# A change to a kernel

A Trainium2 kernel in raw Bass. Each change is traced through the code before it is run; then its result is given, and at the end why.

## The inputs

From the reference program:

~~~python
kernel_name = 'mk_adj_preln_d2_adj_r2_5b7474'
_drawn_inputs = setup_inputs
def setup_inputs(seed: int=0):
    np.random.seed(seed)
    _w = jnp.asarray
    def _rec_inputs():
        import jax
        import jax.numpy as jnp
        _gk = jax.random.key(seed)
        x = -0.000929 + 1 * jax.random.normal(jax.random.fold_in(_gk, 1), (4096, 128), jnp.float32)
        _w = (1.0 + jnp.arange(4096, dtype=jnp.float32)) ** (-0.5)
        _w = _w / _w.mean()
        _pij = jnp.clip(0.000976562 * _w[:, None] * _w[None, :], 0.0, 1.0)
        _a = jax.random.uniform(jax.random.fold_in(_gk, 2), (4096, 4096)) < _pij
        adj = _a.astype(jnp.int32)
        return (x, adj)
    x, adj = _rec_inputs()
    def _L0_gnn_setup():
        import jax, jax.numpy as jnp
        import numpy as np
        NEG_INF = -9000000000000000.0
        ALPHA = 0.2
        key = jax.random.key(seed)
        k1, k2, k3, k4 = jax.random.split(key, 4)
        N, F_IN, H, D = (4096, 128, 4, 32)
        h = jax.random.normal(k1, (N, F_IN), dtype=jnp.float32)
        adj = jax.random.randint(k2, (N, N), 0, 2, dtype=jnp.int32)
        W = jax.random.normal(k3, (F_IN, H * D), dtype=jnp.float32) * (1.0 / np.sqrt(F_IN))
        a = jax.random.normal(k4, (1, H, 2 * D), dtype=jnp.float32)
        return {'h': h, 'adj': adj, 'W': W, 'a': a}
    _L0_gnn_all = _L0_gnn_setup()
    _L0_gnn_in = {k: v for k, v in _L0_gnn_all.items() if k in ('W', 'a')}
    del _L0_gnn_all
    def _L1_gnn_setup():
        import jax, jax.numpy as jnp
        import numpy as np
        from jax import lax
        N = 4096
        D = 128
        CHUNK = 128
        key = jax.random.key(seed)
        k1, k2 = jax.random.split(key)
        x = jax.random.normal(k1, (N, D), dtype=jnp.float32)
        adj = jax.random.randint(k2, (N, N), 0, 2, dtype=jnp.int32)
        return {'x': x, 'adj': adj}
    _L1_gnn_all = _L1_gnn_setup()
    _L1_gnn_in = {k: v for k, v in _L1_gnn_all.items() if k in ()}
    del _L1_gnn_all
    return {'x': x, 'adj': adj, 'L0_gnn_W': _L0_gnn_in['W'], 'L0_gnn_a': _L0_gnn_in['a']}
def setup_inputs(seed=0):
    import zlib
    import numpy as np
    out = dict(_drawn_inputs(seed))
    spreads = {}
    factors = {}
    for name, (base, spread) in spreads.items():
        noise = np.random.default_rng([zlib.crc32(name.encode()), seed]).standard_normal(out[name].shape)
        drawn = base * np.exp(spread * noise) if base else spread * noise
        out[name] = jnp.asarray(drawn.astype(out[name].dtype))
    for name, factor in factors.items():
        out[name] = (out[name] * factor).astype(out[name].dtype)
    return out
~~~

## The kernel

This version passes the check below. Parts that the changes do not touch are left out, as marked.

~~~python
import itertools
from contextlib import ExitStack
import concourse.bass as bass
from concourse import mybir
F32 = mybir.dt.float32
I32 = mybir.dt.int32
I16 = mybir.dt.int16
BF16 = mybir.dt.bfloat16
F16 = mybir.dt.float16
ALU = mybir.AluOpType
ACT = mybir.ActivationFunctionType
AX = mybir.AxisListType.X
P = 128
# ... lines 14 to 23 left out
def general_path(nc, x, adj, W, a, out):
    N, D = x.shape
    H = a.shape[1]
    HD = a.shape[2] // 2
    T = N // P
# ... lines 29 to 33 left out
    with ExitStack() as top:
        def sb(name, shape, dt=F32):
            return top.enter_context(nc.sbuf_tensor(name, shape, dt))
        ps = top.enter_context(nc.psum_tensor("ps", [P, 8, 512], F32))
# ... lines 38 to 42 left out
        xs = sb("xs", [P, T, D])
# ... lines 44 to 56 left out
        hp = sb("hp", [P, D])
        pooled = sb("pooled", [P, 8])
        def layernorm(tag, load_x):
            with ExitStack() as ctx:
# ... lines 61 to 69 left out
                def _(sp):
                    if load_x:
                        sp.dma_start(wx[:, 0:D], W).then_inc(w_in, 16)
                        sp.dma_start(abc[:, :], a.rearrange("o h k -> o (h k)").broadcast_to([P, 2 * D])).then_inc(w_in, 16)
                        sp.dma_start(xs[:, :, :], x_v).then_inc(x_in, 16)
# ... lines 75 to 162 left out
        def dense_attention():
            with ExitStack() as ctx:
# ... lines 165 to 178 left out
                def _(dve):
                    nc.vector.memset(hp[:, :], 0.0).then_inc(tile_done, 1)
                    dve.wait_ge(tile_done, 1)
                    with dve.Fori(0, T) as t:
# ... lines 183 to 186 left out
                        for h in range(H):
# ... lines 188 to 196 left out
                            ch.step(nc.vector.tensor_scalar(hp[:, h * HD:(h + 1) * HD], ps[:, 4, 0:HD], rinv[:, h:h + 1], None, ALU.mult))
                        xt = xs[:, bass.ds(t, 1), :].rearrange("p o d -> p (o d)")
                        nc.vector.tensor_scalar(u[:, 0:D], hp[:, :], 0.0, None, ALU.min).then_inc(elu_in, 1)
                        dve.wait_ge(elu_out, t + 1)
                        ch.step(nc.vector.scalar_tensor_tensor(out=u[:, 0:D], in0=hp[:, :], scalar=0.0, in1=u[:, D:2 * D], op0=ALU.max, op1=ALU.add))
                        ch.step(nc.vector.tensor_scalar(u[:, 0:D], u[:, 0:D], -1.0, None, ALU.add))
                        ch.step(nc.vector.tensor_scalar(hp[:, :], xt, 1.0, None, ALU.mult))
                        ch.step(nc.vector.tensor_tensor(hp[:, :], hp[:, :], u[:, 0:D], ALU.add))
                        nc.vector.tensor_scalar(xt, hp[:, :], 1.0, None, ALU.mult).then_inc(tile_done, 1)
                        dve.wait_ge(tile_done, t + 2)
                @block.scalar
                def _(act):
                    with act.Fori(0, T) as t:
                        for h in range(H):
                            act.wait_ge(e_ready, t * H + h + 1)
                            nc.scalar.activation(u[:, :], u[:, :], ACT.Exp, bias=nmax[:, h:h + 1],
# ... lines 213 to 218 left out
                        nc.scalar.activation(u[:, D:2 * D], u[:, 0:D], ACT.Exp).then_inc(elu_out, 1)
# ... lines 220 to 243 left out
        def dense_max():
            with ExitStack() as ctx:
# ... lines 246 to 253 left out
                def _(sp):
                    with sp.Fori(0, N // NB) as i:
                        for b in range(NB):
                            sp.wait_ge(copied, i * NB + NB)
                            sp.dma_start(tb[:, b, :].bitcast(I32), adj[bass.ds(i * NB + b, 1), :].broadcast_to([P, N])).then_inc(mask_in[b], 16)
# ... lines 259 to 262 left out
                def _(dve):
                    nc.vector.memset(pooled[:, 0:NB], 0.0).then_inc(copied, NB)
                    dve.wait_ge(copied, NB)
                    with dve.Fori(0, N // NB) as i:
                        for b in range(NB):
                            dve.wait_ge(mask_in[b], i * 16 + 16)
                            nc.vector.memset(pooled[:, NB:NB + 1], 0.0)
                            nc.vector.tensor_tensor_reduce(out=u[:, :], in0=hT[:, :], in1=tb[:, b, :].bitcast(I32), scale=1.0, scalar=0.0,
# ... lines 271 to 274 left out
                    for t in range(T):
                        dve.wait_ge(tr_done, t + 1)
                        nc.vector.tensor_tensor(hn[:, t, :], ps[:, t % 4, 0:D], xs[:, t, :], ALU.add).then_inc(summed, 1)
# ... lines 278 to 289 left out
def tile_rows(table, t0, t1):
    pieces = []
    for a, b, strided in ROW_GROUPS:
        lo, hi = max(a, t0), min(b, t1)
        if lo < hi:
            rows = table[a * P:b * P, :].rearrange("(p g) d -> p g d" if strided else "(g p) d -> p g d", p=P)
            pieces.append((slice(lo, hi), rows[:, lo - a:hi - a, :]))
    return pieces
def edge_batches(tiles):
# ... lines 299 to 302 left out
    hubs = [(0, r, 8, 32, 4, 3) for r in range(8)]
    cuts = [1, 2, 4, 7, 10, 16, 22, 28, tiles]
    return [hubs[0:4], hubs[4:8]] + [[unit(t) for t in range(a, b)] for a, b in zip(cuts, cuts[1:])]
# ... lines 306 to 309 left out
BITS = 8
BIG = 1e30
WORD = 2.0 ** -25
class Plan:
    def __init__(self, tiles):
        self.batches = edge_batches(tiles)
        self.units = [u for b in self.batches for u in b]
        self.n, self.nb = len(self.units), len(self.batches)
        self.unit0, self.size, self.at, self.block0, self.free_after = [], [], [], [], []
# ... lines 319 to 321 left out
        for k, batch in enumerate(self.batches):
            size = sum(u[5] for u in batch)
            self.unit0.append(un)
            un += len(batch)
            self.size.append(size)
            self.block0.append(n)
            offs = [sum(u[5] for u in batch[:j]) for j in range(len(batch))]
# ... lines 329 to 343 stand in the diff
            for u in batch:
                self.word_at.append(at)
                at += 8 * u[4]
            self.word_room = max(self.word_room, at)
        self.blocks = n
        self.last = [max(i for i in range(self.n) if self.units[i][0] == t) for t in range(tiles)]
        self.batch_of_unit = [k for k, b in enumerate(self.batches) for _ in b]
    def steps(self, k):
        u = self.batches[min(k, self.nb - 1)][0]
        return u[3] // sublist(u) - 1
    def wide(self, k):
        return self.batches[min(k, self.nb - 1)][0][3] + 7 + self.steps(k)
    def third(self, k, heads):
        batch = self.batches[k]
        return heads if batch[0][2] == 1 and self.size[k] * (self.wide(k) + heads) + len(batch) <= 512 else 0
    def whole(self, k):
        return [] if k == 0 or not 0 <= k < self.nb else [0, 1] if k == 1 else [k]
    def tiles(self, k):
        return sorted({u[0] for j in self.whole(k) for u in self.batches[j]})
def edge_path(nc, x, adj, W, a, out, top, missed):
    N, D = x.shape
    H = a.shape[1]
    HD = a.shape[2] // 2
    T = N // P
    WX = D + 2 * H
    C = N // BITS
    plan = Plan(T)
    RING = plan.ring
    NV, NB, NBT = plan.n, plan.blocks, plan.nb
# ... lines 373 to 378 left out
    ps = top.enter_context(nc.psum_tensor("psf", [P, 8, 512], F32))
# ... lines 380 to 382 left out
    xs = sb("xsf", [P, T, D])
    idx = sb("idx", [P, NB], I32)
# ... lines 385 to 388 left out
    adjt = sb("adjf", [P, NA, N // 2], I32)
    flags = adjt[:, :, :].rearrange("p a n -> p (a n)").bitcast(BF16)[:, 0:NB * P]
    keep_table = nc.dram_tensor("keep_table", [NB, P], BF16).ap()
    def edge_attention():
      with ExitStack() as ctx:
        def sbl(name, shape, dt=F32):
            return ctx.enter_context(nc.sbuf_tensor(name, shape, dt))
        def sem(name):
            return ctx.enter_context(nc.semaphore(name))
        U = max(len(b) for b in plan.batches)
        XW = max(len(b) * (plan.wide(k) + plan.third(k, H)) for k, b in enumerate(plan.batches))
        SK = max(sum(u[5] for u in b) * b[0][3] for b in plan.batches)
        UK = max(len(b) * b[0][3] for b in plan.batches)
        SIZE = max(plan.size)
# ... lines 403 to 405 left out
        near = sbl("near", [P, SIZE * P], F16)
# ... lines 407 to 413 left out
        packw = sbl("packw", [P, BITS, P], F16)
# ... lines 415 to 418 left out
        maskk = sbl("maskk", [P, BITS], I32)
        qpos = sbl("qpos", [P, MAXB])
        rown = sbl("rown", [P, 1])
        X = sbl("X", [P, 2, XW])
        Xb = sbl("Xb", [P, 2, XW], BF16)
        s3 = sbl("s3", [P, 3, T, H], BF16)
# ... lines 425 to 431 stand in the diff
        part = sbl("part", [P, max(len(b) * b[0][4] for b in plan.batches)])
        place = sbl("place", [P, max(plan.size[k] * max(1, plan.steps(k)) for k in range(plan.nb))])
        slot_q = sbl("slot_q", [P, SIZE])
        eq = sbl("eq", [P, 2, SK], BF16)
        sq = sbl("sq", [P, RING, H])
        jq = sbl("jq", [P, 3, SIZE])
        e = sbl("e", [P, 24, H])
        SCANNED = max(plan.size[2:])
        HALO = 32
        LINE = P + 2 * HALO
        assert max(b[0][3] for b in plan.batches[2:]) <= HALO and SCANNED * H <= P
# ... lines 443 to 445 left out
        upto = sbl("upto", [SCANNED * H, LINE])
        mline = sbl("mline", [SCANNED * H, LINE])
# ... lines 448 to 454 stand in the diff
        mrem = sbl("mrem", [P, U, H])
        m3 = sbl("m3", [P, 2, U, 3, H], BF16)
# ... lines 457 to 460 left out
        ag = sbl("ag", [P, 2, U, D + H])
        den = sbl("den", [P, U, H])
# ... lines 463 to 469 stand in the diff
        agg = sbl("agg", [P, T, 2])
        veps = sbl("veps", [P, T])
# ... lines 472 to 499 left out
        hp_ready, ex_ready, var1_ready, rstd1_ready = sem("hp_ready"), sem("ex_ready"), sem("var1_ready"), sem("rstd1_ready")
        h1_ready, h1_stored = sem("h1_ready"), sem("h1_stored")
# ... lines 502 to 504 left out
        for k in range(NBT):
            oq_n.append(oq_n[-1] + -(-plan.size[k] // 8) + (k >= 2))
        gat_need, tot = [], [0, 0]
        for k in range(NBT):
            tot[k % 2] += 16 * plan.size[k]
            gat_need.append(tot[k % 2])
        NWH = sum(len(tile_rows(wh_table, t, t + 4)) for t in range(0, T, 4))
        POINTS = 4
        FLAGS = [(0, plan.block0[NBT - 2]), (plan.block0[NBT - 2], NB)]
        POOL_LN = T // 8 - 1
        NCONST = 1 + BITS + 8 + 1
        TAKE = [1, 4, 4, 3, 3, 4, 4, 4]
        TAKE += [T - 1 - sum(TAKE)]
        def taken(k, j):
            if k < 0:
                return plan.last[0] + 1
            part = (TAKE[k] * (j + 1) // POINTS if k else TAKE[0] if j >= 0 else 0) if k < len(TAKE) else 0
            tiles = sum(TAKE[:k]) + part
# ... lines 523 to 528 stand in the diff
        @block.sync
        def _(sp):
            sp.dma_start(wx[:, 0:D], W).then_inc(w_in, 16)
# ... lines 532 to 538 left out
            for c in range(4):
                for ts, rows in tile_rows(x, c * T // 4, (c + 1) * T // 4):
                    sp.dma_start(xs[:, ts, :], rows).then_inc(x_in[c], 16)
# ... lines 542 to 546 left out
            line = keep_table.rearrange("(o n) e -> o (n e)", o=1)
            loads = 0
            for f, (lo, hi) in enumerate(FLAGS):
# ... lines 550 to 552 left out
                for c in range(lo, hi, 30):
                    d = min(c + 30, hi)
                    sp.dma_start(flags[:, c * P:d * P], line[:, c * P:d * P].broadcast_to([P, (d - c) * P])).then_inc(flags_in, 16)
# ... lines 556 to 558 left out
        def _(pool):
# ... lines 560 to 564 left out
            for k in range(BITS):
# ... lines 566 to 587 left out
            for c in range(4):
                g = slice(c * T // 4, (c + 1) * T // 4)
                pool.wait_ge(var0_ready, c + 1)
                for t in range(c * T // 4, c * T // 4 + POOL_LN):
                    last = nc.gpsimd.tensor_scalar(hn[:, t, :], xs[:, t, :], agg[:, t, 0:1], 0.0, ALU.subtract, ALU.max)
                last.then_inc(c0_pool, 1)
                nc.gpsimd.tensor_tensor(rstd[:, g], veps[:, g], half[:, g], ALU.pow).then_inc(rstd0_ready, 1)
            for g in range(1, T // 4):
                pool.wait_ge(whx_ready, 4 * g + 4)
                nc.gpsimd.tensor_tensor(whsum, whx[:, 0:4, 0:D] if g == 1 else whsum, whx[:, 4 * g:4 * g + 4, 0:D], ALU.add
                                        ).then_inc(summed, 1)
# ... lines 599 to 607 stand in the diff
                if k < NBT:
                    pool.wait_ge(idx_ready, k + 1)
                    if plan.free_after[k] >= 0:
# ... lines 611 to 617 stand in the diff
                        if b == 12 and 2 < k < NBT - 1:
                            pool.wait_ge(sel_done, k + 2)
                        if b == 12 and k == NBT - 1:
# ... lines 621 to 625 left out
        def _(act):
# ... lines 627 to 657 left out
                    summed_to += 1
                    sum_words(summed_to)
            def diagonals(k):
# ... lines 661 to 669 stand in the diff
                    at, B = plan.off[k][u] * P, plan.batches[k][u][5]
                    act.wait_ge(mid_ready, k + 1)
                    if k:
                        act.wait_ge(r_ready, plan.unit0[k])
                    nc.scalar.activation(near[:, at:at + B * P], iota2[:, 0:B * P], ACT.Abs, bias=mid[:, u:u + 1],
                                         scale=per_n[:, u:u + 1]).then_inc(near_ready, 1)
            def one_hots(k):
                for j in range(0, plan.size[k], 8):
                    nb = min(8, plan.size[k] - j)
# ... lines 679 to 681 left out
                    nc.scalar.copy(OQ[:, plan.at[k] + j:plan.at[k] + j + nb, :],
                                   ps[:, 5 - 2 * ((oq_n[k] + j // 8) % 2), :].bitcast(BF16)[:, 0:nb * P].rearrange("p (b q) -> p b q", q=P)
                                   ).then_inc(oq_ready, 1)
            def stops_out(k):
                if k >= 2:
                    n, R = oq_n[k + 1] - 1, plan.size[k] * H
# ... lines 688 to 693 left out
            def exponentials(k):
                for j in plan.whole(k):
                    act.wait_ge(d_ready, j + 1)
                    bl = slice(plan.at[j], plan.at[j] + plan.size[j])
                    nc.scalar.activation(G[:, bl, D:D + H], dq[:, bl, :], ACT.Exp).then_inc(p_ready, 1)
            def elus(k):
# ... lines 700 to 706 stand in the diff
                    if k - 2 >= 1:
                        act.wait_ge(hp_ready, k - 2)
                    nc.scalar.copy(ag[:, k % 2, j, :], ps[:, 6 + t % 2, 0:D + H]).then_inc(ag_ready, 1)
            def h1_out(f):
                tl = plan.tiles(f)
                if tl:
                    act.wait_ge(rstd1_ready, f)
# ... lines 714 to 720 stand in the diff
                        if f == NBT - 1:
                            if j < len(tl) // 2:
                                act.wait_ge(above_mean, j + 1)
                                nc.scalar.activation(rows_h[:, j, :], rows_h[:, j, :], ACT.Copy, scale=rstd[:, t:t + 1]).then_inc(last_h1_ready, 1)
                        else:
                            nc.scalar.activation(rows_h[:, j, :], xs[:, t, :], ACT.Relu, bias=bias[:, t:t + 1],
                                                 scale=rstd[:, t:t + 1]).then_inc(h1_ready, 1)
                    if f == NBT - 1:
                        act.wait_ge(last_h1_ready, len(tl))
                    else:
                        act.wait_ge(h1_ready, tl[-1] + 1)
                    (_, rows), = tile_rows(h1_table, tl[0], tl[-1] + 1)
                    act.dma_start(rows, rows_h).then_inc(h1_stored, 16)
            sum_words_to(words_done(-1, POINTS - 1))
            for k in range(NBT + 1):
                if k in (NBT - 1, NBT):
                    f = k - NBT + 1
                    act.wait_ge(keep_turned, f + 1)
                    nb = FLAGS[f][1] - FLAGS[f][0]
# ... lines 740 to 746 stand in the diff
                    exponentials(k - 2)
                if k < NBT:
                    one_hots(k)
                sum_words_to(words_done(k, 1))
                if k == 1:
                    act.wait_ge(wh_stored, 16 * NWH)
                    act.wait_ge(mean_done, 1)
                    nc.scalar.copy(mwh[:, 0:D], ps[:, 7, 0:D]).then_inc(mean_ready, 1)
# ... lines 755 to 765 stand in the diff
            sums_out(NBT - 1, slice(0, 2))
            elus(NBT - 2)
            sums_out(NBT - 1, slice(2, None))
            h1_out(NBT - 3)
            elus(NBT - 1)
            h1_out(NBT - 2)
            h1_out(NBT - 1)
            act.wait_ge(h1_stored, 16 * (NBT - 1))
        @block.tensor
        def _(pe):
            def pack(t):
# ... lines 777 to 779 left out
                for k in range(BITS):
# ... lines 781 to 793 left out
            for g in range(T // 4 + 1):
# ... lines 795 to 812 left out
                if g == 2:
                    pe.wait_ge(consts, NCONST)
                    pe.wait_ge(packw_ready, BITS + 1)
# ... lines 816 to 819 left out
            def pack_to(last):
                nonlocal packs
                while packs < last:
                    packs += 1
                    pack(packs)
            def offsets(k):
                nu, K = len(plan.batches[k]), plan.batches[k][0][3]
                pe.wait_ge(x_ready, k + 1)
                if k:
                    pe.wait_ge(sel_read, k)
                Xk = X[:, k % 2, 0:nu * plan.wide(k)].rearrange("p (u w) -> p u w", u=nu)
                nc.tensor.matmul(ps[:, 2, 512 - nu:512], tri[:, :], Xk[:, :, K + 1], start=True, stop=True).then_inc(off_done, 1)
            def max_back(k):
                if 2 <= k < NBT:
                    R = plan.size[k] * H
                    pe.wait_ge(mline_ready, k - 1)
                    nc.tensor.transpose(ps[:, 4, 3 * P:3 * P + R], mline[0:R, HALO:HALO + P], ident[0:R, 0:R]).then_inc(mline_done, 1)
                elif plan.whole(k):
                    pe.wait_ge(max_ready, k)
                    nblk = 0
                    for j in plan.whole(k):
                        for u, unit in enumerate(plan.batches[j]):
# ... lines 842 to 847 left out
            def select(k):
                W_, two = plan.wide(k), plan.third(k, H)
                WT = W_ + two
                pe.wait_ge(xb_ready, k + 1)
                for u, unit in enumerate(plan.batches[k]):
# ... lines 853 to 867 left out
            def turn(k):
                for j in range(0, plan.size[k], 8):
# ... lines 870 to 872 left out
                    for b in range(j, min(j + 8, plan.size[k])):
# ... lines 874 to 881 left out
            def end_lines(k):
                if k >= 2:
                    n, S = oq_n[k + 1] - 1, plan.size[k]
# ... lines 885 to 890 left out
            def score_lines(k):
                S = plan.size[k]
                pe.wait_ge(lr_ready, k - 1)
                to_lines(ps[0:S * H, 4, 0:3 * P], ee[:, k % 2, :, :], S, ident).then_inc(lines_done, 1)
            def scores_by_row(j):
                if j >= 2:
                    return score_lines(j)
                Kj = plan.batches[j][0][3]
                pe.wait_ge(e2_ready, j + 1)
                pe.wait_ge(oq_ready, oq_n[j + 1])
                for u, unit in enumerate(plan.batches[j]):
                    for b in range(unit[5]):
                        o = plan.off[j][u] + b
                        last = nc.tensor.matmul(ps[:, 4, u * Kj * H:(u + 1) * Kj * H], OQ[:, plan.at[j] + o, :],
                                                E2[:, o * Kj * H:(o + 1) * Kj * H], start=(b == 0), stop=(b == unit[5] - 1))
                last.then_inc(rowe_done, 1)
            def aggregate(k, part=slice(None)):
                tl = plan.tiles(k)
                if tl:
                    pe.wait_ge(oq_ready, oq_n[k] + -(-plan.size[k] // 8))
                for t in tl[part]:
                    pe.wait_ge(g_ready, t + 1)
                    if t >= 2:
                        pe.wait_ge(ag_ready, t - 1)
                    blocks = [plan.at[j] + plan.off[j][u] + b for j in plan.whole(k)
                              for u, unit in enumerate(plan.batches[j]) if unit[0] == t for b in range(unit[5])]
                    for n, b in enumerate(blocks):
                        nc.tensor.matmul(ps[:, 6 + t % 2, 0:D + H], OQ[:, b, :], G[:, b, 0:D + H], start=(n == 0), stop=False)
                    if t == 0:
# ... lines 920 to 926 stand in the diff
                pe.wait_ge(keep_ready, f + 1)
                pe.wait_ge(words_summed, T - 1)
                nc.tensor.transpose(ps[0:hi - lo, 0, :].bitcast(BF16)[:, f * P:(f + 1) * P], keep[:, lo:hi], identb[:, :]).then_inc(keep_turned, 1)
# ... lines 930 to 943 stand in the diff
                    means()
                pack_to(words_free(k, 0))
                pack_to(words_free(k, 1))
                if k == NBT:
                    aggregate(k - 2, slice(0, 3))
                    scores_by_row(k - 1)
                    aggregate(k - 2, slice(3, 5))
# ... lines 951 to 962 stand in the diff
            step = ch.step
            V = nc.vector
# ... lines 965 to 970 left out
            def apart(ins):
                n = mark(ins)
                yield
                need(n)
            def together(*stages):
                stages = list(stages)
                while stages:
                    stages = [st for st in stages if next(st, True) is None]
# ... lines 979 to 981 left out
            for k in range(BITS):
# ... lines 983 to 994 left out
            for c in range(4):
                dve.wait_ge(x_in[c], 16 * len(tile_rows(x, c * T // 4, (c + 1) * T // 4)))
                ts = range(c * T // 4, (c + 1) * T // 4)
                for t in ts:
                    n = mark(V.bn_stats(stats[:, t % 8, :], xs[:, t, :]))
# ... lines 1000 to 1005 left out
                for t in ts[POOL_LN:]:
                    last = V.tensor_scalar(hn[:, t, :], xs[:, t, :], agg[:, t, 0:1], 0.0, ALU.subtract, ALU.max)
# ... lines 1008 to 1022 left out
            def extract(k):
# ... lines 1024 to 1047 left out
                yield from apart(V.tensor_scalar(wi[:, 0:nu * K].rearrange("p (u k) -> p u k", u=nu), src, 1.0 / WORD, None, ALU.mult))
                cnd = cand[:, 0:nu * K * BITS]
                yield from apart(V.tensor_tensor(cnd.rearrange("p (k b) -> p k b", b=BITS), spread(wi[:, 0:nu * K], nu * K, BITS),
                                     maskk[:, :].rearrange("p (o k) -> p o k", o=1).broadcast_to([P, nu * K, BITS]), ALU.bitwise_and))
# ... lines 1052 to 1056 left out
                for q in range(0, M, 8):
                    for u, m in lists:
                        n = mark(V.max(Xk[:, u, m + q:m + q + 8], cnd[:, (u * K + m) * BITS:(u * K + m + M) * BITS]))
                    if q + 8 < M:
                        for i, (u, m) in enumerate(lists):
                            yield
                            need(n - len(lists) + 1 + i)
                            c = slice((u * K + m) * BITS, (u * K + m + M) * BITS)
# ... lines 1065 to 1070 left out
                yield from apart(V.tensor_scalar(vk, Xk[:, :, 0:K], float(C), None, ALU.is_ge))
                mark(V.tensor_copy(Xk[:, :, K + 2], rown[:, :].broadcast_to([P, nu])))
                if steps:
                    cg = part[:, 0:nu * (steps + 1)].rearrange("p (u g) -> p u g", u=nu)
                    yield from apart(V.tensor_reduce(cg, vk.rearrange("p u (g m) -> p u g m", m=M), AX, ALU.add))
# ... lines 1076 to 1079 left out
            def rows_of_edges(k):
                batch = plan.batches[k]
                nu, K = len(batch), batch[0][3]
                wide, two = plan.wide(k), plan.third(k, H)
# ... lines 1084 to 1109 left out
                if plan.free_after[k] >= 0:
                    dve.wait_ge(agg_done, plan.tiles(plan.free_after[k])[-1] + 1)
                yield
                need(n)
                yield from apart(V.tensor_copy(Xh[0][:, :, 0:own], Xk[:, :, 0:own]))
                V.tensor_tensor(Xh[1][:, :, 0:own], Xk[:, :, 0:own], Xh[0][:, :, 0:own], ALU.subtract).then_inc(xb_ready, 1)
                for us in ([range(nu)] if nu < 3 else [range(0, nu // 2), range(nu // 2, nu)]):
# ... lines 1117 to 1120 left out
                    V.tensor_scalar(Rm[:, plan.at[k] + B0:plan.at[k] + B1, :].rearrange("p b q -> p (b q)"), near[:, B0 * P:B1 * P], 1.0, None,
                                    ALU.is_lt).then_inc(r_ready, len(us))
            def edges(k):
# ... lines 1124 to 1129 left out
                two = plan.third(k, H)
# ... lines 1131 to 1150 left out
                pr = prod[:, 0:S * K].rearrange("p (b k) -> p b k", b=S)
                slot = kq[:, bl]
                if steps:
                    yield from apart(V.tensor_tensor(place[:, 0:S], sel[:, :, K + 3], kq[:, bl], ALU.add))
                    yield from apart(V.scalar_tensor_tensor(out=place[:, 0:S], in0=place[:, 0:S], scalar=float(sublist(batch[0])), in1=place[:, 0:S],
                                                            op0=ALU.is_ge, op1=ALU.mult))
                    slot = slot_q[:, 0:S]
                    yield from apart(V.tensor_tensor(slot, kq[:, bl], place[:, 0:S], ALU.max))
                yield from apart(V.tensor_tensor(eqk, slots[:, 0:K].rearrange("p (o k) -> p o k", o=1).broadcast_to([P, S, K]),
# ... lines 1160 to 1163 left out
                yield from apart(V.tensor_reduce(jq[:, 0, 0:S], pr, AX, ALU.add))
                n = mark(V.tensor_scalar(high[:, bl].bitcast(I32), jq[:, 0, 0:S].bitcast(I32), 255 << 23, None, ALU.bitwise_and))
                m = mark(V.tensor_scalar(jq[:, 1, 0:S].bitcast(I32), jq[:, 0, 0:S].bitcast(I32), 23, 9,
# ... lines 1167 to 1169 left out
                yield from apart(V.scalar_tensor_tensor(out=jq[:, 2, 0:S], in0=jq[:, 0, 0:S], scalar=-float((127 + 9) * C),
                                                        in1=high[:, bl], op0=ALU.add, op1=ALU.subtract))
                need(m)
                V.scalar_tensor_tensor(out=idx[:, bl], in0=jq[:, 1, 0:S].bitcast(I32), scalar=float((127 + 9) * C),
                                       in1=jq[:, 2, 0:S], op0=ALU.max, op1=ALU.add).then_inc(idx_ready, 1)
            def line_ends(k):
                S = plan.size[k]
# ... lines 1177 to 1180 left out
            def scores(k):
                K, S = plan.batches[k][0][3], plan.size[k]
                at = slice(plan.at[k], plan.at[k] + S)
                dve.wait_ge(gathered[k % 2], gat_need[k])
                if k >= 2:
                    ek = ee[:, k % 2, 1:1 + S, :]
                    yield from apart(V.tensor_tensor(ek, sq[:, at, :], G[:, at, D:D + H], ALU.add))
                    V.scalar_tensor_tensor(out=ek, in0=ek, scalar=ALPHA, in1=ek, op0=ALU.mult, op1=ALU.max).then_inc(lr_ready, 1)
                    return
                yield from apart(V.tensor_tensor(e[:, at, :], sq[:, at, :], G[:, at, D:D + H], ALU.add))
                yield from apart(V.scalar_tensor_tensor(out=e[:, at, :], in0=e[:, at, :], scalar=ALPHA, in1=e[:, at, :], op0=ALU.mult, op1=ALU.max))
                eqk = eq[:, k % 2, 0:S * K].rearrange("p (b k o) -> p b k o", b=S, o=1).broadcast_to([P, S, K, H])
                ek = e[:, at, :].rearrange("p b (o h) -> p b o h", o=1).broadcast_to([P, S, K, H])
                V.tensor_tensor(E2[:, 0:S * K * H].rearrange("p (b k h) -> p b k h", b=S, k=K), eqk, ek, ALU.mult
                                ).then_inc(e2_ready, 1)
            def maxima(k):
                tl = plan.tiles(k)
# ... lines 1198 to 1201 left out
                if k >= 2:
                    R = plan.size[k] * H
                    dve.wait_ge(oq_ready, oq_n[k + 1])
                    dve.wait_ge(lines_done, k - 1)
                    yield from apart(V.tensor_tensor_scan(upto[0:R, :], stops[0:R, k % 2, 0:LINE], ps[0:R, 4, P - HALO:2 * P + HALO], -BIG, ALU.add, ALU.max))
# ... lines 1207 to 1213 left out
                yield from apart(V.tensor_scalar(vk, vk, -1.0, BIG, ALU.add, ALU.mult))
                dve.wait_ge(rowe_done, k + 1)
                emk = em[:, 0:nu * K, :]
                yield from apart(V.tensor_tensor(emk, ps[:, 4, 0:nu * K * H].rearrange("p (k h) -> p k h", h=H), spread(vk, nu * K, H), ALU.add))
                o = mv[:, 4 * k:4 * k + nu, :] if k < 2 else mrow[:, 0:nu, :]
                yield from apart(V.tensor_reduce(o, emk.rearrange("p (u k) h -> p u h k", u=nu), AX, ALU.max))
                if k == 0:
                    return
                if k == 1:
                    nu = 1
                    yield from apart(V.tensor_reduce(mrow[:, 0, :], mv[:, :, :].rearrange("p v h -> p h v"), AX, ALU.max))
                mr, mm, m_ = mrow[:, 0:nu, :], mrem[:, 0:nu, :], m3[:, (k + 1) % 2, 0:nu, :, :]
                yield from apart(V.tensor_copy(m_[:, :, 0, :], mr))
                yield from apart(V.tensor_tensor(mm, mr, m_[:, :, 0, :], ALU.subtract))
                yield from apart(V.tensor_copy(m_[:, :, 1, :], mm))
                V.tensor_tensor(m_[:, :, 2, :], mm, m_[:, :, 1, :], ALU.subtract).then_inc(max_ready, 1)
            def less_max(k):
                if k >= 2:
                    S = plan.size[k]
# ... lines 1233 to 1239 left out
                for j in plan.whole(k):
                    S = plan.size[j]
                    at = slice(plan.at[j], plan.at[j] + S)
                    mb_ = ps[:, 4, n0 * 12:(n0 + S) * 12].rearrange("p (b a h) -> p b h a", b=S, a=3)
                    yield from apart(V.tensor_reduce(dq[:, at, :], mb_, AX, ALU.add))
                    yield from apart(V.tensor_tensor(dq[:, at, :], e[:, at, :], dq[:, at, :], ALU.subtract))
                    V.tensor_scalar(dq[:, at, :], dq[:, at, :], 0.0, None, ALU.min).then_inc(d_ready, 1)
                    n0 += S
            def distances_to_max(k):
                yield from maxima(k)
                if plan.whole(k):
                    yield
                    yield from less_max(k)
            def weigh(k):
                for j in plan.whole(k):
                    dve.wait_ge(p_ready, j + 1)
                    for u, unit in enumerate(plan.batches[j]):
# ... lines 1257 to 1259 left out
                        last = V.tensor_tensor(g, g, G[:, bl, D:D + H].rearrange("p b (h o) -> p b h o", o=1).broadcast_to(
# ... lines 1261 to 1264 left out
            def finish(k, lo=0, hi=None):
                tl = plan.tiles(k)
                hi = hi or len(tl)
                nt = hi - lo
                g = slice(tl[lo], tl[hi - 1] + 1)
                sums_k, hp_k = ag[:, k % 2, lo:hi, :], hp[:, lo:hi, :]
                dve.wait_ge(ag_ready, tl[hi - 1] + 1)
                yield from apart(V.reciprocal(den[:, lo:hi, :], sums_k[:, :, D:D + H]))
                scaled = V.tensor_tensor(hp_k.rearrange("p t (h d) -> p t h d", h=H),
                                         sums_k[:, :, 0:D].rearrange("p t (h d) -> p t h d", h=H),
                                         den[:, lo:hi, :].rearrange("p t (h o) -> p t h o", o=1).broadcast_to([P, nt, H, HD]),
                                         ALU.mult)
                if hi == len(tl):
                    scaled.then_inc(hp_ready, 1)
                    dve.wait_ge(hp_ready, k)
                else:
                    yield from apart(scaled)
                yield from apart(V.scalar_tensor_tensor(out=xs[:, g, :].rearrange("p t d -> p (t d)"), in0=hp_k.rearrange("p t d -> p (t d)"), scalar=0.0,
                                                        in1=xs[:, g, :].rearrange("p t d -> p (t d)"), op0=ALU.max, op1=ALU.add))
            def finish_rest(k):
                tl = plan.tiles(k)
                nt = len(tl)
# ... lines 1287 to 1293 stand in the diff
                yield
                need(n)
                for t in tl:
                    n = mark(V.bn_aggr(agg[:, t, :], stats[:, t % 8, :]))
                yield
                need(n)
                V.tensor_scalar(veps[:, g], agg[:, g, 1], EPS, None, ALU.add).then_inc(var1_ready, 1)
                V.tensor_scalar(bias[:, g], agg[:, g, 0], -1.0, None, ALU.mult).then_inc(var1_ready, 1)
            def split_scores():
                dve.wait_ge(whx_ready, T)
                s_all = whx[:, :, D + H:D + 2 * H]
                E3 = E2[:, 0:T * H].rearrange("p (t h) -> p t h", h=H)
# ... lines 1306 to 1310 left out
            def split_mean():
                dve.wait_ge(mean_ready, 2)
                step(V.tensor_copy(mwh3[:, 0, :], mwh[:, :]))
                step(V.tensor_tensor(mwh[:, :], mwh[:, :], mwh3[:, 0, :], ALU.subtract))
                step(V.tensor_copy(mwh3[:, 1, :], mwh[:, :]))
                V.tensor_tensor(mwh3[:, 2, :], mwh[:, :], mwh3[:, 1, :], ALU.subtract).then_inc(mean_split, 1)
            def when(there, stage, k):
                return [stage(k)] if there else []
# ... lines 1319 to 1325 stand in the diff
                        together(finish(k - 3, 0, 3))
                    together(*when(k - 2 < NBT, less_max, k - 2))
                    together(*when(k - 2 < NBT, weigh, k - 2))
# ... lines 1329 to 1340 stand in the diff
                together(*when(k - 2 > 1, weigh, k - 2))
                together(*when(new, edges, k))
                if 2 <= k < NBT:
                    line_ends(k)
                together(*when(0 <= k - 2 < 2, maxima, k - 2))
                if k in (NBT - 3, NBT - 1):
                    lo, hi = FLAGS[0 if k == NBT - 3 else 1]
# ... lines 1348 to 1356 stand in the diff
                V.tensor_scalar(last_h1[:, j, :], xs[:, t, :], agg[:, t, 0:1], 0.0, ALU.subtract, ALU.max).then_inc(above_mean, 1)
            dve.wait_ge(above_mean, len(tl))
            dve.wait_ge(rstd1_ready, NBT - 1)
            for j, t in enumerate(tl[len(tl) // 2:], len(tl) // 2):
# ... lines 1361 to 1374 left out
    def edge_max():
      with ExitStack() as ctx:
        def sbl(name, shape, dt=F32):
            return ctx.enter_context(nc.sbuf_tensor(name, shape, dt))
# ... lines 1379 to 1385 left out
        SIZES += [1] * (NB - sum(SIZES))
        GROUPS = [(sum(SIZES[:g]), w) for g, w in enumerate(SIZES)]
        assert sum(SIZES) == NB and max(SIZES) == Q and NEAR <= NG
        GROUP_OF = [g for g, w in enumerate(SIZES) for _ in range(w)]
# ... lines 1390 to 1408 left out
        def _(pool):
            for g, (n0, w) in enumerate(GROUPS):
# ... lines 1411 to 1416 left out
        def _(act):
            for g, (n0, w) in enumerate(GROUPS):
                act.wait_ge(back_done, g + 1)
                if g >= 3:
                    act.wait_ge(pool_done, ends_to(sum(GROUPS[g - 3]) - 1))
                nc.scalar.copy(Sb[:, g % 3, 0:w * P], ps[:, BACK[g % 3], 0:w * P]).then_inc(sb_ready, 1)
        @block.tensor
        def _(pe):
            pe.wait_ge(ones_ready, 1)
            nc.tensor.matmul(ps[:, 6, 0:3], onesf[:, :], missed[:, 0:3], start=True, stop=True).then_inc(miss_done, 1)
            for step in range(len(GROUPS) + 2):
                if step < len(GROUPS):
                    g, (n0, w) = step, GROUPS[step]
                    pe.wait_ge(found[g % NG], 16 * sum(SIZES[g % NG:g + 1:NG]))
# ... lines 1431 to 1457 left out
        def _(dve):
# ... lines 1459 to 1466 left out
            ch.step(V.tensor_copy(missed[:, 3:4].bitcast(I32), missed[:, 2:3]))
            def row_maxima(m):
# ... lines 1469 to 1472 left out
                if F > 1:
                    if r == 0:
                        last = V.tensor_copy(pl[:, 0, :], o)
                    else:
                        last = V.tensor_tensor(pl[:, 0, :], pl[:, 0, :], o, ALU.max)
                    last.then_inc(pool_used, 1)
                    dve.wait_ge(pool_used, i + 1)
                    if r == F - 1:
                        V.scalar_tensor_tensor(out=rows_out[:, t, :], in0=pl[:, 0, :], scalar=-1.0, in1=xs[:, t, :],
                                               op0=ALU.add, op1=ALU.add).then_inc(out_ready, 1)
                else:
                    V.scalar_tensor_tensor(out=rows_out[:, t, :], in0=o, scalar=-1.0, in1=xs[:, t, :],
                                           op0=ALU.add, op1=ALU.add).then_inc(pool_used, 1)
            for step in range(len(GROUPS) + 2):
                if step < len(GROUPS):
# ... lines 1488 to 1496 left out
                    if g >= 3:
                        dve.wait_ge(pool_done, ends_to(sum(GROUPS[g - 3]) - 1))
# ... lines 1499 to 1518 left out
def gnn_kernel(nc, x, adj, W, a, out):
    with ExitStack() as kept:
        missed = kept.enter_context(nc.sbuf_tensor("missed", [P, 4], F32))
        with ExitStack() as top:
            edge_path(nc, x, adj, W, a, out, top, missed)
        gap = nc.values_load(missed[0:1, 3:4].bitcast(I32), min_val=0, max_val=1 << 24)
# ... lines 1525 to 1528 left out
def kernel(**inputs):
# ... lines 1530 to 1535 left out
    for name in _INS:
        a = _np.ascontiguousarray(inputs[name])
        arrays[f"in_{name}_dram"] = a
        args.append(nc.dram_tensor(f"in_{name}_dram", a.shape, _mybir.dt.from_np(a.dtype), kind="ExternalInput").ap())
    for i, (shape, dtype) in enumerate(_OUTS):
        dt = _mybir.dt.from_np(_np.dtype(dtype))
        args.append(nc.dram_tensor(f"out_{i}_dram", shape, dt, kind="ExternalOutput").ap())
# ... lines 1543 to 1546 left out
~~~

## The check

Each version is built for the chip and then run in the instruction-level simulator with its race detector on. The run must end, and the outputs must be finite and agree with the reference within bounds. A version can fail by a data race, a semaphore race, a deadlock, NaN or inf, wrong values, a read of memory that it has not written, or a refusal by the build. The simulator fills memory that was never written with NaN and refuses most reads of bytes that still belong to an earlier tile.

## Change 1, to the kernel above

~~~diff
--- before.py
+++ after.py
@@ -329,15 +329,12 @@
             self.off.append(offs)
             self.unit_block0 += [n + o for o in offs]
             n += size
-        users = [[0, 1]] + [[k] for k in range(2, self.nb)]
-        room = [max(sum(self.size[k] for k in u) for u in users[s::3]) for s in range(3)]
-        for i, user in enumerate(users):
-            at = sum(room[:i % 3])
-            for k in user:
-                self.at.append(at)
-                at += self.size[k]
-                self.free_after.append(users[i - 3][-1] if i >= 3 else -1)
-        self.ring = sum(room)
+        hubs, gap = self.size[0] + self.size[1], self.size[2] + self.size[3]
+        third = hubs + gap + self.size[4] - self.size[7]
+        self.at = [0, self.size[0], hubs, hubs + self.size[2], hubs + gap, 0, max(self.size[5:]), third, 0, max(self.size[5:])]
+        self.free_after = [-1, -1, -1, -1, -1, 1, 3, 4, 5, 6]
+        self.ring = hubs + gap + self.size[4]
+        assert self.nb == 10 and self.at[6] + self.size[6] <= third and self.at[8] + self.size[8] <= self.at[6]
         self.word_at, self.word_room = [], 0
         for k, batch in enumerate(self.batches):
             at = 0 if k == self.nb - 1 else self.word_room
@@ -425,7 +422,8 @@
         s3b = sbl("s3b", [P, U, H], BF16)
         wd = sbl("wd", [P, plan.word_room])
         wi = sbl("wi", [P, UK], I32)
-        cand = sbl("cand", [P, UK * BITS], I32)
+        assert SIZE * P >= 2 * UK * BITS
+        cand = near[:, :].bitcast(I32)[:, 0:UK * BITS]
         valid = sbl("valid", [P, 3, UK])
         mid = sbl("mid", [P, U])
         per_n = sbl("per_n", [P, U])
@@ -448,7 +446,7 @@
         dq = sbl("dq", [P, RING, H])
         E2 = sbl("E2", [P, SK * H])
         em = sbl("em", [P, UK, H])
-        prod = E2[:, 0:SK]
+        prod = em[:, :, :].rearrange("p k h -> p (k h)")[:, 0:SK]
         wsel = sbl("wsel", [P, max(len(b) * b[0][3] for b in plan.batches if 8 * b[0][4] > b[0][3])])
         mv = sbl("mv", [P, 8, H])
         mrow = sbl("mrow", [P, U, H])
@@ -463,7 +461,6 @@
         hp = sbl("hp_f", [P, U, D])
         ex = sbl("ex", [P, U, D])
         dnone = sbl("dnone", [P, U, P], BF16)
-        h1b = sbl("h1b", [P, U, D])
         mwh = sbl("mwh", [P, D + H])
         mwh3 = sbl("mwh3", [P, 3, D + H], BF16)
         stats = sbl("stats", [P, 8, 6])
@@ -523,6 +520,13 @@
             return plan.last[min(tiles, T - 1)] + 1
         def words_done(k, j):
             return max([t for t in range(T) if plan.last[t] < taken(k, j)], default=-1)
+        def ex_of(k):
+            n = len(plan.tiles(k))
+            if k == 1:
+                return ex[:, U - n:U, :]
+            if k == NBT - 2:
+                return E2[:, U * D:(U + n) * D].rearrange("p (t d) -> p t d", d=D)
+            return ex[:, 0:n, :]
         def words_free(k, j):
             return min(words_done(k, j) + 2, T - 1)
         assert all(taken(k, POINTS - 1) >= plan.unit0[k + 1] + len(plan.batches[k + 1]) for k in range(NBT - 1))
@@ -599,9 +603,9 @@
                 pool.wait_ge(summed, g)
             pool.wait_ge(wh_stored, 16 * NWH)
             for k in range(NBT + 3):
-                tl = plan.tiles(k - 3)
-                if tl:
-                    pool.wait_ge(var1_ready, 2 * (k - 3))
+                for j in (1, 2) if k == 5 else (k - 3,) if k > 5 else ():
+                    tl = plan.tiles(j)
+                    pool.wait_ge(var1_ready, 2 * j)
                     g = slice(tl[0], tl[-1] + 1)
                     ch.step(nc.gpsimd.tensor_tensor(rstd[:, g], veps[:, g], half[:, g], ALU.pow))
                     nc.gpsimd.tensor_tensor(bias[:, g], bias[:, g], rstd[:, g], ALU.mult).then_inc(rstd1_ready, 1)
@@ -611,7 +615,7 @@
                         pool.wait_ge(agg_done, plan.tiles(plan.free_after[k])[-1] + 1)
                     for b in range(plan.size[k]):
                         n = plan.block0[k] + b
-                        if b == (7, 8, 9)[min(k, 2)] and 1 <= k <= 2 or b == 7 and 2 < k < NBT - 1:
+                        if b == 8 and k == 1 or b == 9 and k == 2 or b == 7 and 2 < k < NBT - 1:
                             pool.wait_ge(off_done, k + 2)
                         if b == 7 and k == NBT - 1:
                             pool.wait_ge(lines_done, k - 2)
@@ -661,9 +665,9 @@
                 tl = plan.tiles(k)
                 if tl:
                     act.wait_ge(none_ready, k)
-                    if k > 1:
+                    if k > 2:
                         act.wait_ge(agg_done, tl[0])
-                for j, t in enumerate(tl):
+                for j, t in enumerate(tl, k == 2):
                     nc.scalar.activation(dnone[:, j, :], identb[:, :], ACT.Copy, scale=none[:, t:t + 1]).then_inc(dnone_ready, 1)
             def distances(k):
                 for u in range(len(plan.batches[k])):
@@ -700,7 +704,9 @@
                 tl = plan.tiles(k)
                 if tl:
                     act.wait_ge(hp_ready, k)
-                    nc.scalar.activation(ex[:, 0:len(tl), :], hp[:, 0:len(tl), :], ACT.Exp).then_inc(ex_ready, 1)
+                    if 2 < k != NBT - 2:
+                        act.wait_ge(h1_stored, 16 * min(k - 1, NBT - 3))
+                    nc.scalar.activation(ex_of(k), hp[:, 0:len(tl), :], ACT.Exp).then_inc(ex_ready, 1)
             def sums_out(k, part=slice(None)):
                 for j, t in list(enumerate(plan.tiles(k)))[part]:
                     act.wait_ge(agg_done, t + 1)
@@ -714,7 +720,7 @@
                     if f == NBT - 1:
                         rows_h = E2[:, 0:len(tl) * D].rearrange("p (t d) -> p t d", d=D)
                     else:
-                        rows_h = h1b[:, 0:len(tl), :]
+                        rows_h = ex_of(f)
                         if f >= 2:
                             act.wait_ge(h1_stored, 16 * (f - 1))
                     for j, t in enumerate(tl):
@@ -740,7 +746,8 @@
                     nc.scalar.copy(keepT[0:nb, f, :], ps[0:nb, 0, :].bitcast(BF16)[:, f * P:(f + 1) * P]).then_inc(keep_copied, 1)
                 if k < NBT:
                     distances(k)
-                elus(k - 3)
+                if k > 4:
+                    elus(k - 3)
                 diagonals(k - 2)
                 sum_words_to(words_done(k, 0))
                 if k > 3:
@@ -755,11 +762,18 @@
                 sum_words_to(words_done(k, 2))
                 if k == 3:
                     exponentials(1)
-                sums_out(k - 2)
+                if k == 4:
+                    sums_out(1)
+                if k > 3:
+                    sums_out(k - 2)
                 if k < NBT:
                     stops_out(k)
                 sum_words_to(words_done(k, 3))
-                if k < NBT:
+                if k == 4:
+                    elus(1)
+                if k == 5:
+                    h1_out(1)
+                if 4 < k < NBT:
                     h1_out(k - 3)
             exponentials(NBT - 1)
             diagonals(NBT - 1)
@@ -920,7 +934,7 @@
                         pe.wait_ge(mean_split, 1)
                     pe.wait_ge(dnone_ready, t + 1)
                     for h in range(3):
-                        last = nc.tensor.matmul(ps[:, 6 + t % 2, 0:D + H], dnone[:, t - tl[0], :], mwh3[:, h, :], start=False, stop=(h == 2))
+                        last = nc.tensor.matmul(ps[:, 6 + t % 2, 0:D + H], dnone[:, t - tl[0] + (k == 2), :], mwh3[:, h, :], start=False, stop=(h == 2))
                     last.then_inc(agg_done, 1)
             def turn_flags(f):
                 lo, hi = FLAGS[f]
@@ -930,14 +944,16 @@
             for k in range(NBT + 2):
                 if k in (NBT - 1, NBT):
                     turn_flags(k - NBT + 1)
-                if k < NBT:
-                    offsets(k)
+                if k == 0:
+                    offsets(0)
                 pack_to(words_free(k - 1, 3))
-                if k <= NBT and k != 3:
+                if 2 <= k - 2 <= NBT - 2:
                     max_back(k - 2)
                 if k < NBT:
                     select(k)
                     turn(k)
+                if 0 <= k - 2 < 2:
+                    scores_by_row(k - 2)
                 if k == 3:
                     max_back(1)
                 if k == 0:
@@ -951,12 +967,17 @@
                     max_back(k - 1)
                     aggregate(k - 2, slice(5, None))
                 else:
-                    aggregate(k - 2)
+                    if k == 4:
+                        aggregate(1)
+                    if k - 2 > 1:
+                        aggregate(k - 2)
                     if k < NBT:
                         end_lines(k)
-                    if 0 <= k - 1 < NBT:
+                    pack_to(words_free(k, 2))
+                    if k + 1 < NBT:
+                        offsets(k + 1)
+                    if 2 <= k - 1 < NBT:
                         scores_by_row(k - 1)
-                pack_to(words_free(k, 2))
         @block.vector
         def _(dve):
             ch = Chain(dve, chain)
@@ -1287,7 +1308,7 @@
                 g = slice(tl[0], tl[-1] + 1)
                 dve.wait_ge(ex_ready, k)
                 line = lambda ap: ap.rearrange("p t d -> p (t d)")
-                yield from apart(V.scalar_tensor_tensor(out=line(xs[:, g, :]), in0=line(ex[:, 0:nt, :]), scalar=1.0,
+                yield from apart(V.scalar_tensor_tensor(out=line(xs[:, g, :]), in0=line(ex_of(k)), scalar=1.0,
                                                         in1=line(xs[:, g, :]), op0=ALU.min, op1=ALU.add))
                 for t in tl:
                     n = mark(V.bn_stats(stats[:, t % 8, :], xs[:, t, :]))
@@ -1319,7 +1340,8 @@
             take_words(-1, POINTS - 1)
             for k in range(NBT + 3):
                 new = k < NBT
-                together(*when(new, extract, k))
+                if k == 0:
+                    together(extract(0))
                 if k > NBT:
                     together(*when(k - 2 < NBT, maxima, k - 2))
                     if k == NBT + 1:
@@ -1329,12 +1351,15 @@
                     together(finish(k - 3, 3 if k == NBT + 1 else 0))
                     together(finish_rest(k - 3))
                     continue
-                together(*when(plan.tiles(k - 3), finish, k - 3))
+                if k == 5:
+                    together(finish_rest(1))
+                together(*when(k > 4 and plan.tiles(k - 3), finish, k - 3))
                 if k == 0:
                     split_scores()
                 together(*when(new, rows_of_edges, k), *when(2 <= k - 2 < NBT, distances_to_max, k - 2))
+                together(*when(0 <= k - 2 < 2, scores, k - 2))
                 take_words(k, 0)
-                together(*when(plan.tiles(k - 3), finish_rest, k - 3))
+                together(*when(k > 4 and plan.tiles(k - 3), finish_rest, k - 3))
                 take_words(k, 1)
                 if k == 2:
                     split_mean()
@@ -1348,9 +1373,11 @@
                     V.tensor_scalar(keep[:, lo:hi], kq[:, lo:hi], 0.0, None, ALU.is_gt).then_inc(keep_ready, 1)
                 take_words(k, 2)
                 together(*when(k - 2 == 1, less_max, k - 2))
-                together(*when(0 <= k - 1 < NBT, scores, k - 1))
-                together(*when(k - 2 == 1, weigh, k - 2))
                 take_words(k, 3)
+                together(*when(k + 1 < NBT, extract, k + 1), *when(k - 2 == 1, weigh, k - 2))
+                if k == 4:
+                    together(finish(1))
+                together(*when(2 <= k - 1 < NBT, scores, k - 1))
             tl = plan.tiles(NBT - 1)
             last_h1 = E2[:, 0:len(tl) * D].rearrange("p (t d) -> p t d", d=D)
             for j, t in enumerate(tl):
~~~

### Trace

1. The diff, hunk by hunk.
   - Plan: new `at`, `free_after`, `ring` and an assert. These index `G`, `OQ`, `Rm`, `sq`, `dq`.
   - `cand` becomes an I32 view of `near`, and `prod` moves from `E2` to `em`.
   - `h1b` is removed. `ex_of` places exp results and h1 rows in `ex` or `E2`.
   - Pool: `rstd`/`bias` for batches 1 and 2 both at k=5, and the `off_done` throttle is rewritten.
   - ACT: `dnone` slot 1 for batch 2; `elus`, `sums_out`, `h1_out` of batch 1 delayed; new `h1_stored` wait.
   - PE: `offsets(k+1)` at the end of step k, `scores_by_row(0/1)` at steps 2/3, `aggregate(1)` at 4.
   - DVE: `extract(k+1)` at the end of step k, `scores(0/1)` at steps 2/3, `finish(1)` at 4, `finish_rest(1)` at 5.

2. Ring. The hubs make two batches of 4 units with 3 blocks each, so sizes are 12 and 12. The cuts give tiles 1; 2-3; 4-6; 7-9; 10-15; 16-21; 22-27; 28-31, so nb = 10 and each table has ten entries. Batches 0 to 4 are laid end to end.
   - Batch 5 sits at 0 and waits for batch 1's aggregation, which covers the 24 hub blocks. The law `32/sqrt(row)` times 4 gives about 560 edges for each of tiles 7-9, near 15 or 16 blocks, below 24.
   - Batch 6 starts at M = `max(self.size[5:])` and waits for batch 3. The estimate is M about 24, with an end near 48.
   - Batch 7 ends at the ring's end, waits for 4, and by the assert does not meet 6.
   - Batch 8 at 0 waits for 5 and stays below M. Batch 9 at M waits for 6, and its four tiles are smaller than batch 6's.
   - The exact sizes come from `unit`, which is left out, so this rests on the estimate.

3. Can the `free_after` waits deadlock? DVE `rows_of_edges(5)` waits `agg_done` >= 1, and PE issues `aggregate(1)` in step 4. For k=6 it needs batch 3, aggregated in step 5; for k=7 batch 4 in 6; for 8 batch 5 in 7; for 9 batch 6 in 8. Each lies one PE step earlier.

4. `cand` over `near`. `extract(k+1)` follows the `Rm` instruction that reads `near`; both are on VectorE, and `edges(k)` between them waits `sel_done` k+1, which PE raises after it has waited for the `r_ready` of the `Rm` instructions. ACT's writes of `near` precede that read through `near_ready`. Could ACT's `distances(k+1)` overwrite `cand` early? It waits `mid_ready`. The middles need `off_done`, which needs `x_ready`, raised by the finished extraction. Capacity is asserted in the code: `SIZE * P >= 2 * UK * BITS`.

5. `prod` in `em`. UK is at least 4*32 = 128, so `em` has at least 512 words. The hub product is 12*32 = 384. A six-tile batch at 4 blocks per tile needs 24K against UK*H of at least 24K. `edges(k)` uses it before `maxima(k-2)` writes it, on one engine and with `apart` waits between stages. PE never reads `em`.

6. Delayed scores. `eq` has slot k%2. At step 2 `scores(0)` reads slot 0; does `edges(2)` overwrite it first? No, the call to `scores` stands before `edges(k)`; step 3 is alike with slot 1. `E2` is rewritten by `scores(1)` only after `maxima(0)` waited for `rowe_done` 1.

7. `gathered[0]` needs a semaphore question: can batch 2's gathers fill the wait for 192 that belongs to batch 0? Pool waits `idx_ready` 3 before them, and that comes from `edges(2)`, behind `scores(0)` on DVE. The same holds for batch 3 and `scores(1)`. Later, `scores(2)` at the end of step 3 precedes `edges(4)`. No foreign increments meet the wait.

8. PSUM bank 4. PE writes hub scores 0 in step 2 and DVE reads them in `maxima(0)`. The write of step 3 waits `e2_ready` 2, issued after that read. `max_back(1)` waits `max_ready`, and `score_lines(2)` waits `lr_ready` 1 from `scores(2)`, after `less_max(1)`. Bank 2: `offsets(k+1)` waits `sel_read` k+1, after `edges(k)` has read the selection.

9. Deadlock around step 3. ACT's `diagonals(1)` waits `none_ready` 1 and stands before `one_hots(3)`. PE reaches `scores_by_row(1)` after `turn(3)`. If `none` comes only after `rowe_done` 2, does `turn(3)` need `one_hots(3)`? The two alternating banks would permit two groups, and `size[3]` near 16 is two groups. The lines producing `none_ready` and `turn`'s wait are left out; on the visible bank alternation no cycle appears. The dependence of `scores_by_row(1)` on the one-hots is only `oq_n[2]`.

10. Words. PE does `pack_to(words_free(k, 2))` before `offsets(k+1)`, and DVE has `take_words(k, 3)` before `extract(k+1)`. TAKE is at most 4 over 4 points, so point 3 lies within the two-ahead margin. In step 3 ACT runs `exponentials(1)` before summing those words; its `d_ready` comes from `less_max(1)`, before `take_words(3, 3)`. In step 4 ACT's `sums_out(1)` and `(2)` need `weigh(1)`, done in step 3, and `weigh(2)`, earlier in step 4. `elus(1)` comes after the word sums, so `extract(5)` and `finish(1)` can proceed.

11. Pool. The throttle was b == 8 at k=1 and 9 at k=2 already, so that hunk is equivalent. `off_done` k+2 means `offsets(k+1)` in PE step k, ahead of any demand for batch k's gathers. At k=5 Pool waits `var1_ready` 4 from `finish_rest(2)`, which DVE reaches after `rows_of_edges(5)`, before `edges(5)`; neither needs batch 5's gathers.

12. `ex` reuse. `ex_of(1)` is slot 5 and `ex_of(2)` slot 0, disjoint. `elus(3)` waits 32: both stores were issued at ACT step 5. `elus(4)` waits 48, with the third store issued at 6. `elus(7)` at step 10 waits 96, with `h1_out(6)` issued at 9. In the tail `elus(8)` goes to `E2[768:1536]`, inside 384*4 = 1536 words, then `h1_out(7)`, then `elus(9)` waits 112, which is seven stores. `last_h1` is `E2[0:512]`, disjoint. The final wait of 144 matches nine stores. DVE's reads of `ex` precede the h1 rewrite through `var1_ready` and `rstd1_ready`.

13. `dnone` and `ag`. Batch 1 uses slot 0 and batch 2 slot 1 on both ACT and PE. `diagonals(3)` waits `agg_done` 2. `sums_out(1)` and `(2)` use `ag` slots 1 and 0, and `sums_out(3)` waits `hp_ready` 1. `hp` is rewritten by `finish(2)` after `finish_rest(1)` waited `ex_ready` 1.

14. `valid` has three slots. `extract(k+1)` writes slot (k-2)%3, after `maxima(k-2)` in the same step, so the mask is consumed first. `X` slot (k-1)%2 is likewise spent after `edges(k-1)`.

15. Space: `h1b` (3 KiB) and `cand` (at least 4 KiB) go, against a ring growth of a few blocks. The total cannot be formed from the printed lines.

16. No fault is found. The riskiest new access is the delayed hub score path on `gathered[k % 2]`, `eq` and `E2`, closed by placing `scores(k-2)` ahead of `edges(k)` and, for `E2`, by the wait of `maxima(0)` for `rowe_done` 1. What remains is the unseen block sizes and the unseen `none_ready` wait. The forecast is a pass.

Verdict before the run: it passes the check (chance of passing: 82 in 100).

### Result

The version passed the check.

## Why change 1 passed

A near version deadlocked:

~~~text
DeadlockException: Deadlock detected!
simulate(): machine quiescent with 22 timeline(s) still parked — deadlock:
  core 0 I-1328: parked on SemWait { wait: SyncWait { sync_type: semaphore, id: 173, ant_name: Some("h1_stored"), wait_mode: sem_ge_imm, wait_value: Some(112), wait_reg: None }, receive_overhead_ns: 8 }
  core 0 I-4421: parked on SemWait { wait: SyncWait { sync_type: semaphore, id: 169, ant_name: Some("ex_ready"), wait_mode: sem_ge_imm, wait_value: Some(8), wait_reg: None }, receive_overhead_ns: 7 }
[cut]
~~~

From that version to this one:

~~~diff
--- before.py
+++ after.py
@@ -462,5 +462,4 @@
         ex = sbl("ex", [P, U, D])
         dnone = sbl("dnone", [P, U, P], BF16)
-        h1b = ex
         mwh = sbl("mwh", [P, D + H])
         mwh3 = sbl("mwh3", [P, 3, D + H], BF16)
@@ -522,6 +521,11 @@
         def words_done(k, j):
             return max([t for t in range(T) if plan.last[t] < taken(k, j)], default=-1)
-        def ex_at(k):
-            return U - 1 if k == 1 else 0
+        def ex_of(k):
+            n = len(plan.tiles(k))
+            if k == 1:
+                return ex[:, U - n:U, :]
+            if k == NBT - 2:
+                return E2[:, U * D:(U + n) * D].rearrange("p (t d) -> p t d", d=D)
+            return ex[:, 0:n, :]
         def words_free(k, j):
             return min(words_done(k, j) + 2, T - 1)
@@ -701,7 +705,7 @@
                 if tl:
                     act.wait_ge(hp_ready, k)
-                    if k > 2:
-                        act.wait_ge(h1_stored, 16 * (k - 1))
-                    nc.scalar.activation(ex[:, ex_at(k):ex_at(k) + len(tl), :], hp[:, 0:len(tl), :], ACT.Exp).then_inc(ex_ready, 1)
+                    if 2 < k != NBT - 2:
+                        act.wait_ge(h1_stored, 16 * min(k - 1, NBT - 3))
+                    nc.scalar.activation(ex_of(k), hp[:, 0:len(tl), :], ACT.Exp).then_inc(ex_ready, 1)
             def sums_out(k, part=slice(None)):
                 for j, t in list(enumerate(plan.tiles(k)))[part]:
@@ -717,5 +721,5 @@
                         rows_h = E2[:, 0:len(tl) * D].rearrange("p (t d) -> p t d", d=D)
                     else:
-                        rows_h = h1b[:, ex_at(f):ex_at(f) + len(tl), :]
+                        rows_h = ex_of(f)
                         if f >= 2:
                             act.wait_ge(h1_stored, 16 * (f - 1))
@@ -1305,5 +1309,5 @@
                 dve.wait_ge(ex_ready, k)
                 line = lambda ap: ap.rearrange("p t d -> p (t d)")
-                yield from apart(V.scalar_tensor_tensor(out=line(xs[:, g, :]), in0=line(ex[:, ex_at(k):ex_at(k) + nt, :]), scalar=1.0,
+                yield from apart(V.scalar_tensor_tensor(out=line(xs[:, g, :]), in0=line(ex_of(k)), scalar=1.0,
                                                         in1=line(xs[:, g, :]), op0=ALU.min, op1=ALU.add))
                 for t in tl:
~~~

The change drops `h1b`, so one buffer holds both the exp result and the h1 rows, and an exp may overwrite rows whose store is pending. The tightest place is ACT's tail, which runs `elus(NBT - 2)` before `h1_out(NBT - 3)`.

With NBT = 10, steps 5 to 9 issue the stores of batches 1 to 6, so `h1_stored` reaches only 96 before `elus(8)`. The near version waited `16 * (k - 1)` = 112 there. The seventh store came later on the same ACT queue, and the message shows that wait on `h1_stored` 112. The wait on `ex_ready` 8 is likely DVE's `finish_rest(8)`, since `elus(8)` raises that eighth increment.

This version skips the wait by `2 < k != NBT - 2` and sends batch 8 to `E2[:, U * D:(U + n) * D]`, words 768 to 1535. E2 holds at least 384*4 = 1536 words, and `last_h1` uses words 0 to 511. `elus(9)` then waits `16 * min(k - 1, NBT - 3)` = 112, after `h1_out(7)` has been issued. Without the `min` it would wait 128 for `h1_out(8)`, which ACT issues after it.

The deciding rule comes from the code: a wait must not need an increment that the same queue issues later.

On a chip. No chip run of this version is shown, and a pass in the simulator leaves that open.

The trace in hindsight. The forecast was right. Step 12 decided it: six stores (96) before `elus(8)`, which has no store wait and its own part of E2, then 112 for `elus(9)` and 144 at the end. Step 16 ranked the hub score path riskiest, while the near version broke in the tail that step 12 had closed. Step 2 rested on estimated block counts from the left-out `unit`; step 9 on the left-out `none_ready` and `turn` lines; step 14 on left-out uses of `valid`. The pass settles steps 2 and 9 for this schedule in the simulator.

To carry over. When a freed buffer makes an engine wait for its own later-issued stores, count in the peeled tail how many stores precede each wait on that queue, and check that any detour buffer is large enough and disjoint from its other late user.
